# A change to a kernel

A Trainium2 kernel in raw Bass. Each change is traced through the code before it is run; then its result is given, and at the end why.

## The inputs

From the reference program:

~~~python
kernel_name = 'mk_flamingo_gated_d1_seqx_r8_a9c8e6'
~~~

The reference program's inputs, by name, type and shape:

~~~text
x: float32 [16, 128, 256]
ctx_2048: float32 [16, 128, 256]
g_xattn: float32 [1]
g_ffn: float32 [1]
L0_xattn_Wq: float32 [256, 256]
L0_xattn_Wk: float32 [256, 256]
L0_xattn_Wv: float32 [256, 256]
L0_ffn_wq_gate: int32 [704, 256]
L0_ffn_s_gate: float32 [704]
L0_ffn_wq_up: int32 [704, 256]
L0_ffn_s_up: float32 [704]
L0_ffn_wq_down: int32 [256, 704]
L0_ffn_s_down: float32 [256]
~~~

## The kernel

This version passes the check below. Parts that the changes do not touch are left out, as marked.

~~~python
from contextlib import ExitStack
import numpy as np
import concourse.bass as bass
from concourse import mybir
ALU = mybir.AluOpType
ACT = mybir.ActivationFunctionType
AX = mybir.AxisListType
F32 = mybir.dt.float32
F32R = mybir.dt.float32r
F16 = mybir.dt.float16
I32 = mybir.dt.int32
P = 128
HD = 8
LN_EPS = 1e-5
RMS_EPS = 1e-6
ZERO_POINT = 128.0
MID_SCALE = 0.375 ** 0.2
NEWTON_EXCESS = 0.001
START_SCALE = (0.5 * MID_SCALE / (1 - NEWTON_EXCESS)) ** (1 / 3)
START_BITS = 1593900416.0
# ... lines 21 to 27 stand in the diff
HEADS_PER_OCTET = 8
def score_place(n):
    region, i, quadrant = (n // 12, n % 12 // 4, n % 4) if n < 24 else (2, (n - 24) // 4, n % 4)
    head = 12 * region + 3 * quadrant + i if region < 2 else 24 + 2 * quadrant + i
    return head, region, quadrant, i
def score_slot(s, t):
    return 2 * (t % 2) + s // 4, 4 * (t // 2) + s % 4
def lay_out(x, ctx, Wq, Wk, Wv, wq_gate, s_gate, wq_up, s_up, wq_down):
    B, S, D = x.shape
    HID = wq_gate.shape[0]
    KC, NJ, H = D // P, -(-HID // P), D // HD
# ... lines 39 to 45 left out
    w = np.stack([Wq[columns], keys_values[0::2][columns], keys_values[1::2]])
    w_t = w.transpose(0, 2, 1).reshape(3, KC, P, D).transpose(0, 2, 1, 3)
    ctx_t = ctx.transpose(0, 2, 1).reshape(B, KC, P, S).transpose(0, 2, 1, 3)
    gate_up = np.zeros((NJ, 2, P, D), np.int32)
    scales = np.zeros((P, 2, NJ), np.float32)
    full = (NJ - 1) * P
    for a, (w, s) in enumerate(((wq_gate, s_gate), (wq_up, s_up))):
        gate_up[:NJ - 1, a] = w[:full].reshape(NJ - 1, P, D)
# ... lines 54 to 57 left out
    down = np.zeros((NJ, P, D), np.int32)
    down[:NJ - 1] = wq_down.T[:full].reshape(NJ - 1, P, D)
    down[NJ - 1, :LAST] = down[NJ - 1, LAST:2 * LAST] = wq_down.T[full:]
    return [np.ascontiguousarray(a) for a in (x, ctx_t, w_t, gu_t, down.transpose(1, 0, 2), scales)]
def build_program(nc, x, ctx, w_qkv, w_gu, w_dn, s_gu, g_xattn, g_ffn, s_down, out):
    B, S, D = x.shape
    HID = 704
    H = D // HD
    KC = D // P
    NJ = -(-HID // P)
    LAST = HID - (NJ - 1) * P
    PAIRS = B // 2
    OCTETS = H // HEADS_PER_OCTET
    GROUPS = H // 4
    TOK = 2 * S
    assert S == P and D == 2 * P and H == 32 and B % 2 == 0 and NJ == 6
    def rows(j):
        return P if j < NJ - 1 else LAST
    place = score_place
# ... lines 77 to 83 stand in the diff
        if task in ("turn2", "ffn0", "ffn1"):
            return 0 <= p - 1 < PAIRS
        b = 2 * p + int(task[-1])
        ahead = {"out": -1, "v": 1, "v0": 1, "v1": 1, "tur": 2, "qk0": 2, "qk1": 2}[task[:3]]
# ... lines 88 to 97 stand in the diff
    def since(v, least):
        return v >= least if isinstance(v, int) else True
    with ExitStack() as stack:
        def sb(name, shape, dt=F32):
            return stack.enter_context(nc.sbuf_tensor(name, shape, dt))
        def sem(name):
            return stack.enter_context(nc.semaphore(name))
        x_all = sb("x_all", [P, B, D])
        ctx_sb = sb("ctx_sb", [P, B, KC, P])
        w_raw = sb("w_raw", [P, 3, KC, D])
        w_hi = sb("w_hi", [P, 3, KC, D], F32R)
        w_lo = sb("w_lo", [P, 3, KC, D], F32R)
        gu_int = sb("gu_int", [P, NJ, 2, KC, P], I32)
        dn_int = sb("dn_int", [P, NJ, D], I32)
        gu_hi = sb("gu_hi", [P, NJ, 2, KC, P], F32R)
        gu_lo = sb("gu_lo", [P, NJ, 2, KC, P], F32R)
        dn_hi = sb("dn_hi", [P, NJ, D], F32R)
        dn_lo = sb("dn_lo", [P, NJ, D], F32R)
# ... lines 116 to 122 left out
        down_scale = sb("down_scale", [P, D])
# ... lines 124 to 127 left out
        x_stats = sb("x_stats", [P, B, 6])
        x_mean_var = sb("x_mean_var", [P, B, 2])
        x1_stats = sb("x1_stats", [P, 6])
        x1_mean_var = sb("x1_mean_var", [P, 2])
        xn = sb("xn", [P, 2, D])
        x1n = sb("x1n", [P, 2, D])
        x_root = [sb(f"x_root_{part}", [P, B]) for part in ("in", "y", "xy", "v", "p")]
# ... lines 135 to 138 left out
        squares = sb("squares", [P, 2 * D])
# ... lines 140 to 147 left out
        o_turned = sb("o_turned", [P, 2, 3 * P])
        inv_den = sb("inv_den", [P, 12, 3])
        attn = sb("attn", [P, D])
        x2_hi = sb("x2_hi", [P, KC, TOK], F32R)
        x2_lo = sb("x2_lo", [P, KC, TOK], F32R)
        tanh_g = sb("tanh_g", [P, 2, TOK])
        silu2 = sb("silu2", [P, 2, TOK])
        hidden = sb("hidden", [P, 3, TOK])
        h_hi = sb("h_hi", [P, NJ, TOK], F32R)
        h_lo = sb("h_lo", [P, NJ, TOK], F32R)
# ... lines 158 to 164 stand in the diff
        ffn_w_loaded = sem("ffn_w_loaded")
        dn_loaded = sem("dn_loaded")
        ident16_ready = sem("ident16_ready")
        first_turned = sem("first_turned")
        small_loaded = sem("small_loaded")
        gates_loaded = sem("gates_loaded")
        stored = sem("stored")
        ident_zeroed = sem("ident_zeroed")
        ident_ready = sem("ident_ready")
        minus_ready = sem("minus_ready")
# ... lines 175 to 186 left out
        filled = [sem(f"filled{i}") for i in range(NBANK)]
        drained = [sem(f"drained{i}") for i in range(NBANK)]
# ... lines 189 to 215 left out
        x2_hi_ready = sem("x2_hi_ready")
# ... lines 217 to 219 left out
        h_lo_ready = sem("h_lo_ready")
        y_scaled = sem("y_scaled")
        last_y_scaled = sem("last_y_scaled")
        result_ready = sem("result_ready")
        def tile_of(b):
            if isinstance(b, int):
                return x_all[:, b, :]
            return x_all[:, bass.ds(b, 1), :].rearrange("p a d -> p (a d)")
# ... lines 228 to 235 left out
        def first_stack(n):
            return score_ps[0][:].rearrange("p h n -> p (h n)").bitcast(F16)[:, n * GROUPS * P:(n + 1) * GROUPS * P]
# ... lines 238 to 251 left out
        def run(eng, iteration, first=FIRST):
# ... lines 253 to 256 left out
            for p in range(LAST_STEADY + 1, PAIRS + 2):
                iteration(p)
        def here(p, task):
            return exists(p, task) if isinstance(p, int) else True
        def has_tile(p, b):
            return 0 <= b < B if isinstance(p, int) else True
        def ending(p):
            return isinstance(p, int) and p >= PAIRS - 1
        def has_roots(p, b):
            return -2 <= b <= B if isinstance(p, int) else True
        block = stack.enter_context(nc.Block())
        @block.sync
        def _(sp):
# ... lines 270 to 287 left out
            sp.dma_start(down_scale[:], s_down.rearrange("(a d) -> a d", a=1).to_broadcast([P, D])).then_inc(small_loaded, 16)
# ... lines 289 to 291 left out
            load_x(4, 6, B)
            load_context(3, 6, B)
# ... lines 294 to 303 left out
            def store(pair):
                for done in (2 * pair, 2 * pair + 1):
                    sp.wait_ge(result_ready, done + 3)
                    sp.dma_start(dram_tile(out, done), tile_of(done)).then_inc(stored, 16)
            def iteration(p):
                stacks(p, 0)
                if 3 <= p < PAIRS:
# ... lines 311 to 317 left out
            for p in range(FIRST, PAIRS + 2):
                iteration(p)
            sp.wait_ge(stored, 16 * B)
        @block.gpsimd
        def _(pool):
# ... lines 323 to 337 left out
            nc.gpsimd.memset(y_sb[:, 0, :], 0.0).then_inc(result_ready, 1)
            nc.gpsimd.memset(y_sb[:, 1, :], 0.0).then_inc(result_ready, 1)
# ... lines 340 to 348 left out
            def split_hidden(p, q, j):
# ... lines 350 to 353 left out
                if j == NJ - 1:
                    pool.wait_ge(h_lo_ready, n)
                nc.gpsimd.tensor_tensor(lower, hidden[of, j % 3, :], h_hi[of, j, :].bitcast(F32),
                                        ALU.subtract).then_inc(h_lo_ready, 1)
                if j == NJ - 1:
                    pool.wait_ge(h_lo_ready, n + 1)
            def context_lo(p, e):
                b = 2 * p + e
                if has_tile(p, b + 2):
                    pool.wait_ge(ctx_hi_ready, b + 3)
                    nc.gpsimd.tensor_tensor(xc_lo[:, e, KC:2 * KC, :], context_of(b + 2), xc_hi[:, e, KC:2 * KC, :].bitcast(F32),
                                            ALU.subtract).then_inc(ctx_lo_ready, 1)
            def add_attention(p, e):
                b = 2 * p + e - 1
                if has_tile(p, b):
                    k, n = use(p, f"out{e}")
# ... lines 370 to 376 stand in the diff
                pool.wait_ge(drained[k], n)
                nc.gpsimd.tensor_tensor(y_sb[:, e, :], y_sb[:, e, :], down_scale[:], ALU.mult).then_inc(y_scaled, 1)
                pool.wait_ge(y_scaled, done + 1)
                nc.gpsimd.tensor_tensor(tile_of(done), tile_of(done), y_sb[:, e, :], ALU.add).then_inc(result_ready, 1)
            def split_chunks(p, q, chunks):
                if here(p, f"ffn{chunks[0]}"):
                    for j in chunks:
                        split_hidden(p, q, j)
            def iteration(p):
                split_chunks(p - 1, 1, (0, 1))
# ... lines 387 to 391 left out
                if here(p, "ffn5") and has_tile(p, 2 * p):
# ... lines 393 to 396 left out
                if here(p, "y0"):
# ... lines 398 to 406 left out
        def _(act):
# ... lines 408 to 419 left out
            def exp_octet(p, e, t):
# ... lines 421 to 427 left out
                nc.scalar.activation(probs[:, t % 2, :], score_ps[t % 2][:].rearrange("p h n -> p (h n)"),
# ... lines 429 to 434 left out
            def drain_v(p, e):
# ... lines 436 to 439 left out
                k, m = use(p, f"v{e}")
                act.wait_ge(filled[k], m)
# ... lines 442 to 444 left out
                src = bank[k][:, 0:24 * HD].rearrange("p (t i d) -> p t i d", i=3, d=HD)
                nc.scalar.activation(head_view(n, 0), src, ACT.Identity, scale=tanh_gates[:, 0:1])
                src = bank[k][:, 24 * HD:D].rearrange("p (t i d) -> p t i d", i=2, d=HD)
                nc.scalar.activation(head_view(n, 1), src, ACT.Identity, scale=tanh_gates[:, 0:1]).then_inc(drained[k], 1)
            def turn_hi(p, e):
                b = 2 * p + e
                if has_tile(p, b + 2):
                    k, m = use(p, f"turn{e}")
                    act.wait_ge(filled[k], m)
                    nc.scalar.copy(xc_hi[:, e, 0:KC, :].rearrange("p a n -> p (a n)"), bank[k][:, 0:D]).then_inc(xc_hi_ready, 1)
            def context_hi(p, e):
                b = 2 * p + e
                if has_tile(p, b + 2):
                    if isinstance(b, int) and b + 2 in (0, 1, 2, 6):
                        act.wait_ge(ctx_loaded[{0: 0, 1: 1, 2: 2, 6: 3}[b + 2]], 16)
                    if since(b, 0):
                        k, m = use(p, "v0") if e else use(p - 1, "v1")
                        act.wait_ge(filled[k], m)
                    nc.scalar.copy(xc_hi[:, e, KC:2 * KC, :], context_of(b + 2)).then_inc(ctx_hi_ready, 1)
            def square(p, e):
                b = 2 * p + e
                if has_tile(p, b + 2):
                    k, m = use(p, f"qk{e}")
                    act.wait_ge(filled[k], m)
                    if since(b, -1):
                        act.wait_ge(sums_ready, b + 2)
                    nc.scalar.activation(squares[:], bank[k][:], ACT.Square).then_inc(squares_ready, 1)
            def copy_qk(p, e):
                b = 2 * p + e
                if has_tile(p, b + 2):
                    k, m = use(p, f"qk{e}")
                    act.wait_ge(filled[k], m)
                    if since(b, -1):
                        act.wait_ge(unit_ready, b + 2)
                    nc.scalar.copy(qk_raw[:].rearrange("p h d -> p (h d)"), bank[k][:]).then_inc(drained[k], 1)
            def qk_hi(p, e):
                b = 2 * p + e
                if not has_tile(p, b + 2) or isinstance(b, int) and b == -2:
                    return
                act.wait_ge(unit_ready, b + 3)
                if since(b, -1):
                    act.wait_ge(stacked, 32 * (b + 2))
                nc.scalar.copy(qk_parts[:, :, 0, :], qk_unit[:]).then_inc(qk_hi_ready, 1)
            def drain_y(p, e):
                task = f"y{e}"
# ... lines 490 to 496 stand in the diff
                act.wait_ge(result_ready, done + 1)
                nc.scalar.copy(y_sb[:, e, :], bank[k][:, 0:D]).then_inc(drained[k], 1)
            def tanh_chunk(p, q, j):
                task = f"ffn{j}"
                if not here(p, task):
                    return
                k, m = use(p, task)
                n = NJ * (p - q) + j
                act.wait_ge(filled[k], m)
                if isinstance(n, int) and n == 0:
# ... lines 507 to 510 left out
                nc.scalar.activation(tanh_g[0:r, j % 2, :], bank[k][0:r, 0:TOK], ACT.Tanh,
                                     scale=half_gate[0:r, j:j + 1]).then_inc(tanh_g_ready, 1)
            def upper(p, q, j):
                task = f"ffn{j}"
                if not here(p, task):
                    return
                k, m = use(p, task)
# ... lines 518 to 520 left out
            def turn2_hi(p):
                if not here(p, "turn2"):
                    return
                k, m = use(p, "turn2")
                act.wait_ge(filled[k], m)
                nc.scalar.copy(x2_hi[:].rearrange("p c n -> p (c n)"), bank[k][:]).then_inc(x2_hi_ready, 1)
            def begin(p):
# ... lines 528 to 542 left out
                if isinstance(p, int) and p == PAIRS + 1:
                    tanh_chunk(p, 2, 2)
                upper(p - 1, 1, 1)
            def iteration(p):
# ... lines 547 to 553 left out
                if not (isinstance(p, int) and p == PAIRS + 1):
# ... lines 555 to 565 left out
                if not (isinstance(p, int) and p == FIRST):
                    qk_hi(p, 0)
                tanh_chunk(p, 2, 5)
                if not first:
                    turn_hi(p, 1)
                exp_octet(p, 1, 1)
                if isinstance(p, int) and p == 0:
                    power_ffn(1)
                if not ending(p):
                    upper(p, 2, 3)
# ... lines 576 to 581 stand in the diff
                    upper_ffn(0)
                copy_qk(p, 1)
                if first:
                    upper_ffn(1)
                    act.wait_ge(first_turned, 1)
                    nc.scalar.copy(q_stack[:, 0, :, :].rearrange("p g n -> p (g n)"), first_stack(0)).then_inc(stacked, 16)
                    act.wait_ge(first_turned, 2)
                    nc.scalar.copy(k_stack[:, 0, :, :].rearrange("p g n -> p (g n)"), first_stack(1)).then_inc(stacked, 16)
# ... lines 590 to 596 stand in the diff
                tanh_chunk(p, 1, 0)
                qk_hi(p, 1)
                tanh_chunk(p, 1, 1)
                begin(p + 1)
            act.wait_ge(ident_ready, 1)
            nc.scalar.copy(ident16[:], ident[:]).then_inc(ident16_ready, 1)
            context_hi(FIRST, 0)
            upper_weight(1)
            upper_weight(0)
            begin(FIRST)
            run(act, iteration)
        @block.vector
        def _(dve):
            nc.vector.memset(root_in[:], 1.0)
            nc.vector.memset(minus_zero_point[:], -ZERO_POINT).then_inc(minus_ready, 1)
            def root_chain(buffers, cols, count, before, first=1, last=ROOT_STEPS):
                r_in, y, xy, v, q = (b[:, cols] for b in buffers)
                stt = nc.vector.scalar_tensor_tensor
                steps = (
                    lambda: stt(out=xy, in0=r_in, scalar=-1.0, in1=y, op0=ALU.mult, op1=ALU.mult),
                    lambda: stt(out=v, in0=xy, scalar=1.0, in1=y, op0=ALU.mult, op1=ALU.mult),
                    lambda: stt(out=y, in0=v, scalar=3 * START_SCALE ** 2, in1=y, op0=ALU.add, op1=ALU.mult),
                    lambda: stt(out=xy, in0=r_in, scalar=1.0, in1=y, op0=ALU.mult, op1=ALU.mult),
                    lambda: stt(out=v, in0=xy, scalar=1.0, in1=y, op0=ALU.mult, op1=ALU.mult),
                    lambda: stt(out=q, in0=v, scalar=-10 / 3 * MID_SCALE ** 2, in1=v, op0=ALU.add, op1=ALU.mult),
                    lambda: stt(out=y, in0=q, scalar=5 * MID_SCALE ** 4, in1=y, op0=ALU.add, op1=ALU.mult),
                )
                for n in range(first, last + 1):
                    dve.wait_ge(count, before + n)
                    steps[n - 1]().then_inc(count, 1)
# ... lines 627 to 630 left out
            def x_means(i):
# ... lines 632 to 636 left out
                nc.vector.tensor_scalar(x_root[0][:, first:last], x_mean_var[:, first:last, 1], LN_EPS, None,
                                        ALU.add).then_inc(x_eps_added, 1)
                dve.wait_ge(x_eps_added, i + 1)
                nc.vector.tensor_scalar(x_root[1][:, first:last].bitcast(I32), x_root[0][:, first:last].bitcast(I32), -0.5,
                                        START_BITS, ALU.mult, ALU.add).then_inc(x_root_steps, 1)
            def x_roots(i, first=1, last=ROOT_STEPS):
                root_chain(x_root, slice(*BATCHES[i]), x_root_steps, (ROOT_STEPS + 1) * i, first, last)
            def normalize(p, e):
# ... lines 645 to 647 left out
                if isinstance(b, int):
                    batch = 1 + [b < last for first, last in BATCHES].index(True)
# ... lines 650 to 653 left out
                if since(b, 2):
                    k, m = use(p, "turn0") if e else use(p - 1, "turn1")
                    dve.wait_ge(filled[k], m)
                nc.vector.scalar_tensor_tensor(out=xn[:, 1 - e, :], in0=tile_of(b), scalar=x_mean_var[:, one, 0],
                                               in1=x_root[1][:, one].to_broadcast([P, D]), op0=ALU.subtract,
                                               op1=ALU.mult).then_inc(xn_ready, 1)
            def lower_weight(m):
                dve.wait_ge(w_hi_ready, (1, 0, 2).index(m) + 1)
# ... lines 662 to 677 left out
            def root_inputs(p, e):
# ... lines 679 to 683 left out
                if has_tile(p, b - 1):
                    nc.vector.bn_aggr(x1_mean_var[:], x1_stats[:]).then_inc(mean2_ready, 1)
                    dve.wait_ge(mean2_ready, b)
                    nc.vector.tensor_scalar(root_in[:, 2 * H:], x1_mean_var[:, 1:2], LN_EPS, None, ALU.add).then_inc(root_in_ready, 1)
                if has_tile(p, b + 2):
                    dve.wait_ge(sums_ready, b + 3)
                    nc.vector.tensor_scalar(root_in[:, 0:2 * H], sums[:], HD * RMS_EPS, UNIT ** -2, ALU.add, ALU.mult).then_inc(eps_added, 1)
# ... lines 691 to 694 left out
                nc.vector.tensor_scalar(root_y[:].bitcast(I32), root_in[:].bitcast(I32), -0.5, START_BITS, ALU.mult,
                                        ALU.add).then_inc(root_steps, 1)
            def normalize2(p, e):
                b = 2 * p + e - 1
                if not has_tile(p, b):
                    return
                dve.wait_ge(root_steps, (ROOT_STEPS + 1) * (b + 4))
                if since(b, 2):
                    k, m = use(p if e else p - 1, "turn2")
                    dve.wait_ge(filled[k], m)
                nc.vector.scalar_tensor_tensor(out=x1n[:, 1 - e, :], in0=tile_of(b), scalar=x1_mean_var[:, 0:1],
                                               in1=root_y[:, 2 * H:].to_broadcast([P, D]), op0=ALU.subtract,
                                               op1=ALU.mult).then_inc(x1n_ready, 1)
            def roots(p, e, first, last):
                b = 2 * p + e
                if has_roots(p, b):
                    root_chain(root, slice(0, 2 * H + 1), root_steps, (ROOT_STEPS + 1) * (b + 2), first, last)
            def turn_lo(p, e):
                b = 2 * p + e
                if has_tile(p, b + 2):
                    k, m = use(p, f"turn{e}")
                    dve.wait_ge(filled[k], m)
                    dve.wait_ge(xc_hi_ready, b + 3)
                    nc.vector.tensor_tensor(xc_lo[:, e, 0:KC, :].rearrange("p a n -> p (a n)"), bank[k][:, 0:D],
                                            xc_hi[:, e, 0:KC, :].rearrange("p a n -> p (a n)").bitcast(F32),
                                            ALU.subtract).then_inc(drained[k], 1)
            def sum_squares(p, e):
                b = 2 * p + e
                if has_tile(p, b + 2):
                    wait_for_root_buffers(p, b)
                    dve.wait_ge(squares_ready, b + 3)
                    nc.vector.tensor_reduce(sums[:], squares[:].rearrange("p (h d) -> p h d", d=HD), AX.X,
                                            ALU.add).then_inc(sums_ready, 1)
            def qk_norm(p, e):
# ... lines 729 to 732 left out
                k, m = use(p, f"qk{e}")
# ... lines 734 to 736 left out
                nc.vector.tensor_tensor(qk_unit[:], qk_raw[:], root_y[:, 0:2 * H].unsqueeze(2).to_broadcast([P, 2 * H, HD]),
                                        ALU.mult).then_inc(unit_ready, 1)
# ... lines 739 to 748 left out
            def out_reciprocal(p, e):
                b = 2 * p + e - 1
                if has_tile(p, b):
                    k, m = use(p, f"out{e}")
                    dve.wait_ge(filled[k], m)
                    nc.vector.reciprocal(inv_den[:], out_slots(k)[:, :, :, HD]).then_inc(inv_den_ready, 1)
            def out_slots(k):
                blocks = bank[k][:, 0:3 * P].rearrange("p (t c) -> p t c", c=BLOCK)
                return blocks[:, :, 0:3 * SLOTW].rearrange("p t (i c) -> p t i c", c=SLOTW)
            def out_divide(p, e):
# ... lines 759 to 761 left out
                k, m = use(p, f"out{e}")
# ... lines 763 to 765 left out
                for t0, t1, per, h0 in ((0, 8, 3, 0), (8, 12, 2, 24)):
                    dst = attn[:, h0 * HD:(h0 + (t1 - t0) * per) * HD].rearrange("p (t i d) -> p t i d", i=per, d=HD)
                    last = nc.vector.tensor_tensor(dst, out_slots(k)[:, t0:t1, 0:per, 0:HD],
                                                   inv_den[:, t0:t1, 0:per].unsqueeze(3).to_broadcast([P, t1 - t0, per, HD]),
                                                   ALU.mult)
                last.then_inc(drained[k], 1)
            def statistics2(p, e):
                b = 2 * p + e - 1
                if has_tile(p, b):
                    dve.wait_ge(x1_ready, b + 1)
                    nc.vector.bn_stats(x1_stats[:], tile_of(b)).then_inc(stats2_ready, 1)
            def gate(p, q, j):
                task = f"ffn{j}"
                if not here(p, task):
                    return
                k, m = use(p, task)
# ... lines 782 to 786 left out
                nc.vector.scalar_tensor_tensor(out=silu2[hidden_rows(j), j % 2, :], in0=tanh_g[0:r, j % 2, :], scalar=1.0,
                                               in1=bank[k][0:r, 0:TOK], op0=ALU.add, op1=ALU.mult).then_inc(silu2_ready, 1)
            def up(p, q, j):
                task = f"ffn{j}"
                if not here(p, task):
                    return
                k, m = use(p, task)
                n = NJ * (p - q) + j
                dve.wait_ge(silu2_ready, n + 1)
                if since(n, 3):
                    dve.wait_ge(h_lo_ready, n - 1 if j == 2 and not isinstance(p, int) else n - 2)
                of = hidden_rows(j)
                half = slice(TOK, 2 * TOK) if j < NJ - 1 else slice(0, TOK)
                nc.vector.scalar_tensor_tensor(out=hidden[of, j % 3, :], in0=silu2[of, j % 2, :], scalar=scales[of, 2, j:j + 1],
                                               in1=bank[k][of, half], op0=ALU.mult, op1=ALU.mult).then_inc(drained[k], 1)
            def lower_piece(n):
                dve.wait_ge(w_power_steps, n // 3 + 1)
                nc.vector.scalar_tensor_tensor(out=ffn_piece(n, gu_lo, dn_lo), in0=ffn_piece(n, gu_int, dn_int), scalar=-ZERO_POINT,
                                               in1=ffn_piece(n, gu_hi, dn_hi).bitcast(F32), op0=ALU.add,
                                               op1=ALU.subtract).then_inc(ffn_lo_ready, 1)
            def turn2_lo(p):
                if not here(p, "turn2"):
                    return
                k, m = use(p, "turn2")
                dve.wait_ge(filled[k], m)
                dve.wait_ge(x2_hi_ready, p)
# ... lines 813 to 827 stand in the diff
                    nc.vector.tensor_scalar(half_gate[0:r, j0:j1], scales[0:r, 0, j0:j1], 0.5, None, ALU.mult).then_inc(scale_steps, 1)
                dve.wait_ge(scale_steps, 2)
                for r, j0, j1 in ((P, 0, NJ - 1), (LAST, NJ - 1, NJ)):
                    nc.vector.tensor_tensor(scales[hidden_rows(j0), 2, j0:j1], half_gate[0:r, j0:j1], scales[0:r, 1, j0:j1],
                                            ALU.mult).then_inc(scale_steps, 1)
                dve.wait_ge(tanh_ready, 1)
                nc.vector.tensor_scalar(down_scale[:], down_scale[:], tanh_gates[:, 1:2], None, ALU.mult).then_inc(scale_steps, 1)
            def weight_pieces(p, e, at):
                if not isinstance(p, int):
                    return
                rest = {(0, 1, 2): (6, 10), (0, 0, 1): (10, B)}
# ... lines 839 to 841 left out
                for n in slot.get((p, e, at), ()):
# ... lines 843 to 848 left out
            def first_parts():
                dve.wait_ge(root_steps, ROOT_STEPS + 1)
                k, m = use(FIRST, "qk0")
                dve.wait_ge(drained[k], m)
                nc.vector.tensor_tensor(qk_unit[:], qk_raw[:], root_y[:, 0:2 * H].unsqueeze(2).to_broadcast([P, 2 * H, HD]),
                                        ALU.mult).then_inc(unit_ready, 1)
# ... lines 855 to 860 left out
            def begin(p):
# ... lines 862 to 864 left out
                if isinstance(p, int) and p == PAIRS:
# ... lines 866 to 870 left out
            def first_iteration():
# ... lines 872 to 877 left out
                roots(FIRST, 0, 1, ROOT_STEPS)
# ... lines 879 to 884 left out
                for n in range(1, ROOT_STEPS):
                    x_roots(1, n, n)
                    roots(FIRST, 1, n, n)
                x_roots(1, ROOT_STEPS, ROOT_STEPS)
                normalize(FIRST, 1)
                roots(FIRST, 1, ROOT_STEPS, ROOT_STEPS)
                qk_norm(FIRST, 1)
                scale_setup()
                normalize(0, 0)
                qk_double(FIRST, 2)
                begin(0)
            def iteration(p):
                if isinstance(p, int) and p == FIRST:
                    return first_iteration()
                if isinstance(p, int) and p == 1:
                    any_wide_weight()
                sum_squares(p, 0)
# ... lines 902 to 915 stand in the diff
                        roots(p, 0, n, n)
                        x_roots(2, n, n)
                    normalize2(p, 0)
                else:
                    roots(p, 0, 1, 5)
                    gate(p, 2, 2)
                    roots(p, 0, 6, 6)
                    up(p, 2, 2)
                    roots(p, 0, 7, 7)
                    gate(p, 2, 3)
                    normalize2(p, 0)
# ... lines 927 to 929 left out
                if not (isinstance(p, int) and p == PAIRS):
# ... lines 931 to 939 left out
                weight_pieces(p, 0, 2)
                statistics2(p, 1)
                sum_squares(p, 1)
                root_inputs(p, 1)
                if isinstance(p, int) and p == 2:
                    x_means(3)
                    for n in range(1, ROOT_STEPS + 1):
                        roots(p, 1, n, n)
                        x_roots(3, n, n)
                        if n == 4:
# ... lines 950 to 956 stand in the diff
                normalize(p, 1)
                weight_pieces(p, 1, 0)
                gate(p, 1, 0)
                up(p, 1, 0)
                gate(p, 1, 1)
                up(p, 1, 1)
                weight_pieces(p, 1, 1)
# ... lines 964 to 971 stand in the diff
            def keep_warm(count):
                for n in range(count):
                    nc.tensor.matmul(pv_ps[:, 3 * P:4 * P], ident[:], ident[:], start=True, stop=True)
            def first_stacks():
                pe.wait_ge(qk_parts_ready, 1)
                pe.wait_ge(ident16_ready, 1)
                for n in range(2):
                    rows_of = qk_parts[:, n * H:(n + 1) * H, :, :].rearrange("p h a d -> p (h a d)")
                    for g in range(GROUPS):
                        last = nc.tensor.transpose(first_stack(n)[:, g * P:(g + 1) * P], rows_of[:, g * P:(g + 1) * P], ident16[:])
                    last.then_inc(first_turned, 1)
            def claim(p, task):
                k, m = use(p, task)
                if since(m, 2):
                    pe.wait_ge(drained[k], m - 1)
                return k
            def scores(p, e, t):
# ... lines 989 to 998 left out
                for s in (0, 4, 1, 5, 2, 6, 3, 7):
                    tile, g = score_slot(s, t)
                    of = slice(BLOCK * tile, BLOCK * (tile + 1))
                    last = nc.tensor.matmul(score_ps[t % 2][:, s, :], k_stack[of, e, g, :], q_stack[of, e, g, :],
                                            start=True, stop=True, tile_position=(BLOCK * tile, 0))
                last.then_inc(scores_ready, 1)
            def weigh(p, e, t):
                b = 2 * p + e
                o = OCTETS * b + t - 1
                e, t = (e, t - 1) if t else (1 - e, OCTETS - 1)
                b = b if t < OCTETS - 1 else b - 1
                if not has_tile(p, b):
                    return
                pe.wait_ge(probs_ready, o + 1)
                if t == 0:
                    pe.wait_ge(v_ready_of(p, b, e)[0], v_ready_of(p, b, e)[1])
                    if since(b, 1):
                        pe.wait_ge(o_turned_ready, b)
                for s in range(HEADS_PER_OCTET):
                    h, region, quadrant, i = place(HEADS_PER_OCTET * t + s)
                    last = nc.tensor.matmul(pv_ps[BLOCK * quadrant:BLOCK * (quadrant + 1), region * P:(region + 1) * P],
                                            v_blocks[:, e, h * BLOCK:(h + 1) * BLOCK],
                                            probs[:, t % 2, s * P:(s + 1) * P],
                                            start=(i == 0), stop=(i == (2 if region < 2 else 1)),
                                            tile_position=(0, BLOCK * quadrant))
                last.then_inc(pv_done, 1)
            def v_ready_of(p, b, e):
                if e == 0:
                    k, m = use(p - 1, "v1")
                    return drained[k], m
                k, m = use(p, "v0")
                return drained[k], m
            def turn(p, e):
# ... lines 1032 to 1034 left out
                k = claim(p, f"turn{e}")
                pe.wait_ge(xn_ready, b + 3)
                for c in range(KC):
                    last = nc.tensor.transpose(bank[k][:, c * P:(c + 1) * P], xn[:, e, c * P:(c + 1) * P], ident[:])
                last.then_inc(filled[k], 1)
# ... lines 1040 to 1047 left out
            def queries_keys(p, e):
# ... lines 1049 to 1051 left out
                k = claim(p, f"qk{e}")
# ... lines 1053 to 1055 left out
                project(bank[k][:, D:2 * D], e, 1, 1)
                j, m = use(p, f"turn{e}")
# ... lines 1058 to 1060 left out
                project(bank[k][:, 0:D], e, 0, 0).then_inc(filled[k], 1)
            def values(p, e):
# ... lines 1063 to 1065 left out
                k = claim(p, f"v{e}")
                if isinstance(b, int) and b == -1:
                    pe.wait_ge(v_w_lo_ready, 1)
                project(bank[k][:, 0:D], 1 - e, 1, 2).then_inc(filled[k], 1)
            def out_rows(p, e):
                b = 2 * p + e
                if not has_tile(p, b - 1):
                    return
                k = claim(p, f"out{e}")
                pe.wait_ge(o_turned_ready, b)
                for r in range(3):
                    last = nc.tensor.transpose(bank[k][:, r * P:(r + 1) * P], o_turned[:, 1 - e, r * P:(r + 1) * P], ident[:])
                last.then_inc(filled[k], 1)
            def turn2(p):
                if not here(p, "turn2"):
                    return
                k = claim(p, "turn2")
                pe.wait_ge(x1n_ready, 2 * p)
                for c in range(KC):
                    for e in range(2):
                        last = nc.tensor.transpose(bank[k][:, c * TOK + e * P:c * TOK + (e + 1) * P], x1n[:, e, c * P:(c + 1) * P], ident[:])
                last.then_inc(filled[k], 1)
            def chunk(p, j, wide_weights):
                task = f"ffn{j}"
                if not here(p, task):
                    return
                k = claim(p, task)
                if j == 0:
                    i, m = use(p, "turn2")
                    pe.wait_ge(drained[i], m)
                if wide_weights and isinstance(p, int) and p <= 2:
                    pe.wait_ge(ffn_lo_ready, j + 1)
                for a in range(2 if j < NJ - 1 else 1):
                    n = 0
                    for c in range(KC):
                        for w, xx in products(wide_weights, gu_hi, gu_lo, x2_hi, x2_lo):
                            n += 1
                            last = nc.tensor.matmul(bank[k][:, a * TOK:(a + 1) * TOK], w[:, j, a, c, :], xx[:, c, :],
                                                    start=(n == 1), stop=(n == (4 if wide_weights else 2) * KC))
                last.then_inc(filled[k], 1)
            def products(wide_weights, w_upper, w_lower, upper, lower):
                pairs = [(w_upper, upper), (w_upper, lower)]
                return pairs + [(w_lower, upper), (w_lower, lower)] if wide_weights else pairs
            def down_products(wide_weights, j):
                if j < NJ - 1:
                    return products(wide_weights, dn_hi, dn_lo, h_hi, h_lo)
                return [(dn_hi, h_hi), (dn_lo, h_hi)] if wide_weights else [(dn_hi, h_hi)]
            def down(p, e, wide_weights):
                task = f"y{e}"
                if not here(p, task):
                    return
                k = claim(p, task)
                if wide_weights and isinstance(p, int) and p == 2:
                    pe.wait_ge(ffn_lo_ready, PIECES)
                for j in range(NJ):
                    if e == 0:
                        pe.wait_ge(h_lo_ready, NJ * (p - 2) + j + 1)
                    pairs = down_products(wide_weights, j)
                    for n, (w, hh) in enumerate(pairs):
# ... lines 1125 to 1146 stand in the diff
            def attention_begin(p):
                weigh(p, 0, 0)
                scores(p, 0, 0)
                turn(p, 0)
                scores(p, 0, 1)
                out_rows(p, 0)
                weigh(p, 0, 1)
                values(p, 0)
                queries_keys(p, 0)
            def attention_end(p, wide_weights):
                scores(p, 0, 2)
                weigh(p, 0, 2)
                chunk(p, 2, wide_weights)
                chunk(p, 3, wide_weights)
                scores(p, 0, 3)
                weigh(p, 0, 3)
                chunk(p, 4, wide_weights)
                weigh(p, 1, 0)
                scores(p, 1, 0)
                chunk(p, 5, wide_weights)
                turn(p, 1)
                scores(p, 1, 1)
                out_rows(p, 1)
                weigh(p, 1, 1)
                values(p, 1)
                queries_keys(p, 1)
                turn2(p)
                if isinstance(p, int) and p == 1:
                    return
                attention_last(p, wide_weights)
# ... lines 1177 to 1184 stand in the diff
                down(p, 1, wide_weights)
            def first_chunks(p, wide_weights):
# ... lines 1187 to 1195 stand in the diff
            queries_keys(FIRST, 0)
            values(FIRST, 1)
            queries_keys(FIRST, 1)
            keep_warm(WARM[1])
            first_stacks()
            attention(0, False)
            attention(1, False)
            pe.wait_ge(ffn_hi_ready, 3)
            pe.wait_ge(wide_steps, 2)
            any_wide = pe.alloc_register("any_wide")
            pe.reg_load(any_wide, wide[:])
            with pe.If_ne(any_wide, 0):
                attention_last(1, True)
                first_chunks(1, True)
                run(pe, lambda p: pair(p, True), 2)
            with pe.Else():
                attention_last(1, False)
                first_chunks(1, False)
                run(pe, lambda p: pair(p, False), 2)
# ... lines 1215 to 1233 left out
~~~

## The check

Each version is built for the chip and then run in the instruction-level simulator with its race detector on. The run must end, and the outputs must be finite and agree with the reference within bounds. A version can fail by a data race, a semaphore race, a deadlock, NaN or inf, wrong values, a read of memory that it has not written, or a refusal by the build. The simulator fills memory that was never written with NaN and refuses most reads of bytes that still belong to an earlier tile.

## Change 1, to the kernel above

~~~diff
--- before.py
+++ after.py
@@ -21,7 +21,7 @@
 ROOT_STEPS = 7
 UNIT = 64.0
 PIECES = 9
-WARM = (14, 14)
+WARM = (14, 14, 6, 5)
 WIDEST_INTEGER = 3968.0
 BLOCK = 32
 SLOTW = HD + 1
@@ -77,7 +77,13 @@
     BANK_OF = {"turn0": 0, "out0": 2, "v0": 1, "qk0": 0, "ffn2": 1, "ffn3": 2, "ffn4": 0, "ffn5": 1, "turn1": 2,
                "out1": 0, "v1": 1, "qk1": 2, "turn2": 1, "y0": 2, "y1": 0, "ffn0": 2, "ffn1": 1}
     TASKS = list(BANK_OF)
-    NBANK = 3
+    RING, NBANK = 3, 7
+    LAST_BANK_OF = ({"out0": 2, "ffn2": 1, "ffn3": 3, "ffn4": 0, "ffn5": 4, "turn2": 2, "y0": 5, "y1": 6, "ffn0": 1, "ffn1": 3},
+                    {"ffn2": 0, "ffn3": 4, "ffn4": 2, "ffn5": 1, "y0": 3, "y1": 0})
+    def bank_of(p, task):
+        if isinstance(p, int) and p >= PAIRS:
+            return LAST_BANK_OF[p - PAIRS].get(task, BANK_OF[task])
+        return BANK_OF[task]
     def exists(p, task):
         if task in ("ffn2", "ffn3", "ffn4", "ffn5", "y0", "y1"):
             return 0 <= p - 2 < PAIRS
@@ -88,10 +94,10 @@
         return 0 <= b + ahead < B
     FIRST, FIRST_STEADY, LAST_STEADY = -1, 3, PAIRS - 3
     def use(p, task):
-        pos, in_bank = TASKS.index(task), BANK_OF[task]
+        pos, in_bank = TASKS.index(task), bank_of(p, task)
         q = p if isinstance(p, int) else FIRST_STEADY
         n = sum(exists(i, other) for i in range(FIRST, q + 1) for k, other in enumerate(TASKS)
-                if BANK_OF[other] == in_bank and (i < q or k <= pos))
+                if bank_of(i, other) == in_bank and (i < q or k <= pos))
         each = list(BANK_OF.values()).count(in_bank)
         return in_bank, n if isinstance(p, int) else n + each * (p - FIRST_STEADY)
     BATCHES = ((0, 2), (2, 6), (6, 10), (10, B))
@@ -158,7 +164,8 @@
         y_sb = sb("y_sb", [P, 2, D])
         score_ps = [stack.enter_context(nc.psum_tensor(f"score_ps{i}", [P, HEADS_PER_OCTET, P], F32)) for i in range(2)]
         pv_ps = stack.enter_context(nc.psum_tensor("pv_ps", [P, 512], F32))
-        bank = [stack.enter_context(nc.psum_tensor(f"bank{i}", [P, 512], F32)) for i in range(NBANK)]
+        bank = [stack.enter_context(nc.psum_tensor(f"bank{i}", [P, 512], F32)) for i in range(RING)]
+        bank += [score_ps[i][:, 4 * half:4 * half + 4, :].rearrange("p h n -> p (h n)") for i in range(2) for half in range(2)]
         w_loaded = [sem(f"w_loaded{i}") for i in range(3)]
         x_loaded = [sem(f"x_loaded{i}") for i in range(5)]
         ctx_loaded = [sem(f"ctx_loaded{i}") for i in range(4)]
@@ -370,7 +377,7 @@
                     pool.wait_ge(drained[k], n)
                     nc.gpsimd.tensor_tensor(tile_of(b), tile_of(b), attn[:], ALU.add).then_inc(x1_ready, 1)
             def add_y(p, e):
-                if isinstance(p, int) and p == PAIRS + 1:
+                if isinstance(p, int) and p >= PAIRS:
                     return
                 done = 2 * (p - 2) + e
                 k, n = use(p, f"y{e}")
@@ -490,7 +497,7 @@
                 if not here(p, task):
                     return
                 k, m = use(p, task)
-                if isinstance(p, int) and p == PAIRS + 1:
+                if isinstance(p, int) and p >= PAIRS:
                     return
                 done = 2 * (p - 2) + e
                 act.wait_ge(filled[k], m)
@@ -576,6 +583,8 @@
                 upper(p, 2, 4)
                 drain_v(p, 1)
                 context_hi(p + 1, 0)
+                if isinstance(p, int) and p == PAIRS:
+                    turn2_hi(p)
                 upper(p, 2, 5)
                 square(p, 1)
                 if first:
@@ -590,7 +599,8 @@
                 exp_octet(p, 1, 2)
                 if isinstance(p, int) and p == 0:
                     power_ffn(2)
-                turn2_hi(p)
+                if not (isinstance(p, int) and p == PAIRS):
+                    turn2_hi(p)
                 drain_y(p, 0)
                 exp_octet(p, 1, 3)
                 drain_y(p, 1)
@@ -813,15 +823,17 @@
                 nc.vector.tensor_tensor(x2_lo[:].rearrange("p c n -> p (c n)"), bank[k][:],
                                         x2_hi[:].rearrange("p c n -> p (c n)").bitcast(F32),
                                         ALU.subtract).then_inc(drained[k], 1)
-            def add_last_pair():
-                for e in range(2):
-                    k, n = use(PAIRS + 1, f"y{e}")
-                    dve.wait_ge(filled[k], n)
-                    nc.vector.tensor_tensor(y_sb[:, e, :], bank[k][:, 0:D], down_scale[:], ALU.mult).then_inc(last_y_scaled, 1)
-                for e in range(2):
-                    done = B - 2 + e
-                    dve.wait_ge(last_y_scaled, e + 1)
-                    nc.vector.tensor_tensor(tile_of(done), tile_of(done), y_sb[:, e, :], ALU.add).then_inc(result_ready, 1)
+            def add_last_pairs():
+                for pair, scaled in ((PAIRS - 2, squares[:].rearrange("p (e d) -> p e d", e=2)), (PAIRS - 1, y_sb[:])):
+                    steps = 2 * (pair - PAIRS + 2)
+                    for e in range(2):
+                        k, n = use(pair + 2, f"y{e}")
+                        dve.wait_ge(filled[k], n)
+                        nc.vector.tensor_tensor(scaled[:, e, :], bank[k][:, 0:D], down_scale[:], ALU.mult).then_inc(last_y_scaled, 1)
+                    for e in range(2):
+                        done = 2 * pair + e
+                        dve.wait_ge(last_y_scaled, steps + e + 1)
+                        nc.vector.tensor_tensor(tile_of(done), tile_of(done), scaled[:, e, :], ALU.add).then_inc(result_ready, 1)
             def scale_setup():
                 dve.wait_ge(small_loaded, 16 * 2)
                 for r, j0, j1 in ((P, 0, NJ - 1), (LAST, NJ - 1, NJ)):
@@ -902,14 +914,13 @@
                 root_inputs(p, 0)
                 if isinstance(p, int) and p == PAIRS:
                     up(p, 2, 2)
-                    roots(p, 0, 1, 2)
+                    roots(p, 0, 1, 7)
+                    normalize2(p, 0)
                     gate(p, 2, 3)
-                    roots(p, 0, 3, 3)
                     up(p, 2, 3)
-                    roots(p, 0, 4, 7)
-                    normalize2(p, 0)
                     gate(p, 2, 4)
                     up(p, 2, 4)
+                    turn2_lo(p)
                 elif isinstance(p, int) and p == 1:
                     x_means(2)
                     for n in range(1, ROOT_STEPS + 1):
@@ -950,7 +961,8 @@
                             turn2_lo(p)
                 else:
                     roots(p, 1, 1, 4)
-                    turn2_lo(p)
+                    if not (isinstance(p, int) and p == PAIRS):
+                        turn2_lo(p)
                     roots(p, 1, 5, 7)
                 normalize2(p, 1)
                 qk_norm(p, 1)
@@ -964,8 +976,8 @@
                 qk_double(p, 2)
                 begin(p + 1)
             run(dve, iteration)
-            dve.wait_ge(result_ready, B)
-            add_last_pair()
+            dve.wait_ge(result_ready, B - 2)
+            add_last_pairs()
         @block.tensor
         def _(pe):
             pe.wait_ge(ident_ready, 1)
@@ -1125,22 +1137,39 @@
                         last = nc.tensor.matmul(bank[k][:, 0:D], hh[:, j, e * P:(e + 1) * P], w[:, j, :],
                                                 start=(j == 0 and n == 0), stop=(j == NJ - 1 and n == len(pairs) - 1))
                 last.then_inc(filled[k], 1)
-            def down_last(wide_weights):
-                p = PAIRS + 1
-                for chunks in (range(NJ - 2), (NJ - 2,), (NJ - 1,)):
-                    for e in range(2):
-                        if 0 in chunks:
-                            claim(p, f"y{e}")
-                        k, _ = use(p, f"y{e}")
-                        for j in chunks:
-                            if e == 0:
-                                pe.wait_ge(h_lo_ready, NJ * (p - 2) + j + 1)
-                            pairs = down_products(wide_weights, j)
-                            for n, (w, hh) in enumerate(pairs):
-                                last = nc.tensor.matmul(bank[k][:, 0:D], hh[:, j, e * P:(e + 1) * P], w[:, j, :],
-                                                        start=(j == 0 and n == 0), stop=(j == NJ - 1 and n == len(pairs) - 1))
-                        if j == NJ - 1:
-                            last.then_inc(filled[k], 1)
+            def down_part(p, chunks, wide_weights):
+                for e in range(2):
+                    if 0 in chunks:
+                        claim(p, f"y{e}")
+                    k, _ = use(p, f"y{e}")
+                    for j in chunks:
+                        if e == 0:
+                            pe.wait_ge(h_lo_ready, NJ * (p - 2) + j + 1)
+                        pairs = down_products(wide_weights, j)
+                        for n, (w, hh) in enumerate(pairs):
+                            last = nc.tensor.matmul(bank[k][:, 0:D], hh[:, j, e * P:(e + 1) * P], w[:, j, :],
+                                                    start=(j == 0 and n == 0), stop=(j == NJ - 1 and n == len(pairs) - 1))
+                    if NJ - 1 in chunks:
+                        last.then_inc(filled[k], 1)
+            def last_pairs(wide_weights):
+                p = PAIRS
+                weigh(p, 0, 0)
+                out_rows(p, 0)
+                for j in (2, 3, 4, 5):
+                    chunk(p, j, wide_weights)
+                down_part(p, (0, 1, 2), wide_weights)
+                keep_warm(WARM[2])
+                turn2(p)
+                keep_warm(WARM[3])
+                chunk(p, 0, wide_weights)
+                down_part(p, (3, 4), wide_weights)
+                chunk(p, 1, wide_weights)
+                down_part(p, (5,), wide_weights)
+                for j in (2, 3, 4, 5):
+                    chunk(p + 1, j, wide_weights)
+                down_part(p + 1, (0, 1, 2, 3), wide_weights)
+                down_part(p + 1, (4,), wide_weights)
+                down_part(p + 1, (5,), wide_weights)
             def attention(p, wide_weights):
                 attention_begin(p)
                 attention_end(p, wide_weights)
@@ -1177,8 +1206,6 @@
             def attention_last(p, wide_weights):
                 scores(p, 1, 2)
                 weigh(p, 1, 2)
-                if isinstance(p, int) and p == PAIRS + 1:
-                    return down_last(wide_weights)
                 down(p, 0, wide_weights)
                 scores(p, 1, 3)
                 weigh(p, 1, 3)
@@ -1187,9 +1214,10 @@
                 chunk(p, 0, wide_weights)
                 chunk(p, 1, wide_weights)
             def pair(p, wide_weights):
+                if isinstance(p, int) and p >= PAIRS:
+                    return last_pairs(wide_weights) if p == PAIRS else None
                 attention(p, wide_weights)
-                if not (isinstance(p, int) and p == PAIRS + 1):
-                    first_chunks(p, wide_weights)
+                first_chunks(p, wide_weights)
             keep_warm(WARM[0])
             turn(FIRST, 0)
             turn(FIRST, 1)
~~~

### Trace

1. Hunks in order.
- WARM gains 6 and 5.
- `BANK_OF` gains per-pair overrides for p = PAIRS and PAIRS+1; NBANK becomes 7, so `filled` and `drained` have 7 entries.
- `use` counts through `bank_of`.
- `bank[3..6]` become views of halves of `score_ps[0]` and `score_ps[1]`.
- `add_y` and `drain_y` return for p >= PAIRS.
- ACT `turn2_hi(PAIRS)` moves before `upper(p, 2, 5)`.
- `add_last_pairs` serves two pairs, with `squares` and `y_sb` as scratch and `last_y_scaled` up to 4.
- DVE at PAIRS runs roots 1..7 and normalize2 early, with `turn2_lo` after `up(p, 2, 4)`.
- The final DVE wait becomes B - 2.
- PE gets `last_pairs` in place of `down_last`; `pair(PAIRS+1)` does nothing.

2. Are the views legal? A half is 4 x 128 fp32 = 2048 bytes, exactly one PSUM bank. PSUM holds score 2 x 2 banks, pv 1 and ring 3, which is 8 as before. The merge "p h n -> p (h n)" is contiguous, so `bank[k][:, a * TOK:...]` stays in one bank. Bank 3 and 4 are the halves of score_ps[0], 5 and 6 those of score_ps[1].

3. Can the first write of bank 3 meet a live exp read? `claim` waits only for m >= 2, and bank 3 starts at m = 1, so nothing in `claim` protects it. In `last_pairs`, `weigh(p, 0, 0)` comes first: b = 2*PAIRS = B, o = 4B - 1, with b reset to B - 1, a real tile. It runs `pe.wait_ge(probs_ready, o + 1)`, that is 4B, the last exp of all. The exp reads of all score banks are over before PE writes `ffn3`. That wait closes it.

4. Does the order on PE agree with the counting order of `use`?
- Bank 0: ffn4@P, ffn2@P+1, y1@P+1.
- Bank 1: ffn2@P, ffn0@P, ffn5@P+1.
- Bank 2: out0@P, turn2@P, ffn4@P+1.
- Bank 3: ffn3@P, ffn1@P, y0@P+1.
- Bank 4: ffn5@P, ffn3@P+1.
- Banks 5 and 6: y0@P and y1@P.

TASKS lists ffn2..5, turn2, y0, y1, ffn0, ffn1, and within each bank PE issues in that sequence. Each predecessor is drained once: `up` for the ffn tasks, `out_divide` for out0, `turn2_lo` for turn2. The y tasks of P and P+1 have no drain, and no later task takes their banks. In the steady loop `bank_of` with a symbolic p gives BANK_OF, and the sum stops at i = 3; LAST_STEADY is PAIRS - 3, so the overrides never enter.

5. Did dropping the attention calls at PAIRS lose work? turn, qk and v need tile b + 2 or b + 1, past B. out1 needs b - 1 = B. `weigh(p, 0, 1)` turns to tile B, absent. Only weigh(0,0), out0, ffn2..5, turn2, y, ffn0 and ffn1 exist, and `last_pairs` has all of them. At PAIRS+1 only ffn2..5 and y exist; they are there.

6. `keep_warm` in mid-run writes `pv_ps[:, 3 * P:4 * P]`, the same bank as the attention sums. The PSUM page of the Trainium skill warns that different columns of one bank still collide between engines. Who reads pv_ps last? The copy into `o_turned` of tile B - 1. `out_rows(p, 0)` waits `o_turned_ready` at b = B, the count for B tiles, before any of this. No reader remains, and no later weigh uses the sums.

7. Is h_hi, a single buffer, overwritten under the split `down`? ACT writes chunk 0 of pair PAIRS-1 only after `up`, which needs ffn0@P filled. PE issues `down_part(p, (0, 1, 2), ...)` for both e before `chunk(p, 0)`, and the Trainium skill's TensorE page has matmuls complete in order. Chunk 1 follows similarly. Chunks 2..5 come after ffn2@P+1, which is behind `down_part(p, (5,), ...)`. h_lo follows h_hi. The lines 518 to 520 and 350 to 353 are left out.

8. x2_hi: `turn2_hi` waits for turn2@P filled, which PE issues after ffn5@P, the last reader of the old x2. `turn2_lo` also waits that fill. chunk 0 waits `drained[2]` for turn2. Ordered.

9. Is there a cycle at PAIRS?
- PE part (0,1,2) needs h_lo of chunk 2: DVE `up(p, 2, 2)`, ACT upper 2, Pool split; all precede the new waits as far as printed.
- turn2 needs `x1n_ready` 2*PAIRS, given by normalize2(PAIRS, 0), now before gate 3, which needs only roots 1..7 and turn2@P-1 filled.
- ACT reaches turn2_hi after tanh 5 and upper 4. tanh 5 reuses slot 1 after gate 3; upper 4 needs up 4. Both stand on DVE before `turn2_lo`.
- `turn2_lo` waits x2_hi from that ACT copy, then DVE proceeds to gate 5 (its line is left out) and ACT to upper 5.
- PE chunk 0 needs turn2_lo; parts (3,4) need upper 3 and 4; part (5) needs upper 5. None of these waits on chunk 1 or later.

10. The next stretch: ACT's begin(PAIRS+1) does `tanh_chunk(p, 2, 2)` before `upper(p - 1, 1, 1)`. ffn2@P+1 needs bank 0 drained of ffn4@P and PE past part (5); neither needs upper(PAIRS, 1, 1). y1@P+1 claims bank 0 after ffn2@P+1 is drained by up, which does not wait on y. No cycle shows.

11. `result_ready`: 2 memsets plus Pool's adds for pairs 0..PAIRS-3, B - 4 tiles, give B - 2, the new DVE wait. Then DVE raises B-1, B, B+1, B+2, and `store` waits done + 3: tile B-4 at B-1, tile B-1 at B+2. Pool increments nothing afterwards, so no two engines race on a value. `drain_y` at PAIRS, which waited there, returns.

12. Scratch: y_sb was last read by Pool for tile B-5, covered by B - 2. `squares` has 2*D = 512 columns, so the view is [P, 2, 256]. Its last ACT write (tile B-1) is consumed by DVE `sum_squares` through `squares_ready`, and `root_inputs` waits `sums_ready` for that reduce. `last_y_scaled` waits are 1, 2, then 3, 4 with steps 0 and 2: exact. The mult has one PSUM input and one SBUF input, legal on VectorE. Filled[5] and [6] rise once, when `NJ - 1 in chunks`.

13. Accumulation: y0 and y1 at P stay open across turn2, chunks 0, 1 and keep_warm, whose starts clear other banks (2, 1, 3, pv). Banks 5 and 6 see no foreign start. At P+1 the y groups in banks 3 and 0 open after all chunks there.

14. Weighing: no printed line yields a fault. The riskiest access is the PE write of FFN output into score banks with no claim; the `probs_ready` wait at 4B in `weigh` closes it. The remainder lies in left-out lines of ACT, Pool and DVE at PAIRS. The forecast is that the version passes.

Verdict before the run: it passes the check (chance of passing: 83 in 100).

### Result

The version passed the check. It also gave the right result on a Trainium2 chip.

## Why change 1 passed

A near version failed with a data race:

~~~text
RaceCondition: Single-core race (core 0)
WRITE(x2_hi) without proper synchronization with prior op READ(x2_hi) which is PE instruction #1952, but this WRITE is only synchronized with PE instructions through #1926.
Prior Instruction I-6154 :  PE Matmult out=[dt.float32@score_ps0_set+256:[[1024, 128], [1, 256]]] in=[dt.float32r@x2_hi_set:[[512, 128], [1, 256]], dt.float32r@gu_hi_set+768:[[3072, 128], [1, 128]]] start_tensor_calc=True stop_tensor_calc=False tile_size=(128, 128) tile_position=(0, 0) 
Current Instruction I-1186 : ACT TensorCopy wait:S[filled2]>=44 out=[dt.float32r@x2_hi_set:[[512, 128], [1, 512]]] in=[dt.float32@bank2_set:[[512, 128], [1, 512]]]  update:S[x2_hi_ready]++1
~~~

From that version to this one:

~~~diff
--- before.py
+++ after.py
@@ -600,5 +600,6 @@
                 if isinstance(p, int) and p == 0:
                     power_ffn(2)
-                turn2_hi(p)
+                if not (isinstance(p, int) and p == PAIRS):
+                    turn2_hi(p)
                 drain_y(p, 0)
                 exp_octet(p, 1, 3)
~~~

The easiest place to break was the move of ACT's `turn2_hi` at p = PAIRS. The change puts it after `context_hi(p + 1, 0)` under `p == PAIRS`, so the old call needs the guard `if not (isinstance(p, int) and p == PAIRS):`; with it the copy runs once there.

The near version lacks that guard, so the copy is issued twice at PAIRS. Both wait on the same `filled[k]` value. The second passes at once, since turn2 is already filled, and rewrites `x2_hi` with nothing ordering it after the matmuls of `chunk(p, 0)` and `chunk(p, 1)`. The message shows this: an ACT copy from `bank2_set` into `x2_hi_set`, waiting `S[filled2]>=44`, against PE matmult I-6154, which reads `x2_hi_set` and writes `score_ps0_set+256`. That output starts at element 256 of `score_ps[0]`, which lies in `bank[3]` (`bank[4]` begins at element 512); gu_hi at offset 768 is chunk 1 with a = 1 and c = 0, and `LAST_BANK_OF` puts ffn1 in bank 3 at PAIRS alone, so it is ffn1 at PAIRS.

In the passing version the one copy waits for turn2's fill, and PE issues turn2 after `ffn5`, the last reader of the old x2; matmuls complete in order, as the TensorE skill page states. The rule is the message's: a write needs synchronization with the prior read.

The trace in hindsight. The forecast was right. Step 8 decided it: "`turn2_hi` waits for turn2@P filled, which PE issues after ffn5@P, the last reader of the old x2" holds for the single copy. It did not mention the guard on the old call site, and step 1 records the move only as "moves before", so the line separating the near version went unnamed. Recounted and sound: `result_ready` 2 + (B - 4) = B - 2, the `last_y_scaled` waits 1 to 4, the seven banks and 4B for `probs_ready`. Steps 7, 9 and 14 rest partly on left-out lines; the pass settles those doubts for the checker, and the chip run gave the right result.

To carry over. When a call is moved to an earlier place for one iteration only, check that the old call is skipped for that same iteration: a repeated copy whose wait is already met can overwrite its buffer while matmuls issued after the first copy still read it.
